# Clustered token embedding, decay-memory attention and a 64-expert feed-forward layer

A Trainium2 kernel in raw Bass, and a series of changes to it. Each change is traced through the code, then its result is given.

The kernel takes eight sequences of 512 tokens through a clustered embedding, a decay-memory attention block and a feed-forward layer whose experts are handled as 33 pairs. Preparatory loops do the early steps of sequences 0 and 1 and the late steps of sequence 0. Then iteration b of `sequences` runs the pairs of sequence b, the late steps of b + 1 and the early steps of b + 2, at loop positions given by `DVE_AT`, `PE_AT`, `ACT_AT` and `POOL_AT`. For each pair TensorE fills `bank_g` and `bank_u`, ScalarE, VectorE and Pool build the `hid` slot, and TensorE accumulates the result in `bank_y`, which ScalarE copies to `ffn_t` for a final transpose, addition and store. Every engine has its own instruction stream, and counted semaphores order them.

## The inputs

The reference program's inputs, by name, type and shape:

~~~text
x: int32 [8, 512]
L0_tok_fine_embed_w: float32 [25000, 64]
L0_tok_coarse_embed_w: float32 [64, 64]
L0_tok_loc_to_cluster_w: float32 [64, 25000]
L0_tok_loc_to_cluster_b: float32 [64]
L0_attn_basis: float32 [128, 128]
L0_attn_q_coeffs: float32 [128, 128]
L0_attn_k_coeffs: float32 [128, 128]
L0_attn_v_coeffs: float32 [128, 128]
L0_attn_o_coeffs: float32 [128, 128]
L0_attn_decay_logit: float32 []
L0_attn_mem_out_scale: float32 []
L0_attn_read_coeffs: float32 [128, 128]
L0_attn_write_coeffs: float32 [128, 128]
L0_attn_channel_mix: float32 [128, 128]
L0_attn_bias: float32 [128]
L0_attn_op_out_scale: float32 []
L0_attn_mem_scale: float32 [1]
L0_attn_op_scale: float32 [1]
L0_ffn_router_w: float32 [64, 128]
L0_ffn_bias: float32 [64]
L0_ffn_shared_w_gate: float32 [2, 64, 128]
L0_ffn_shared_w_up: float32 [2, 64, 128]
L0_ffn_shared_w_down: float32 [2, 128, 64]
L0_ffn_w_gate: float32 [64, 64, 128]
L0_ffn_w_up: float32 [64, 64, 128]
L0_ffn_w_down: float32 [64, 128, 64]
~~~

## The kernel

This version passes the check below. Parts that the changes do not touch are left out, as marked.

~~~python
from contextlib import ExitStack
import concourse.bass as bass
from concourse import mybir
F32 = mybir.dt.float32
F32R = mybir.dt.float32r
I32 = mybir.dt.int32
ALU = mybir.AluOpType
ACT = mybir.ActivationFunctionType
AX = mybir.AxisListType
P = 128
BATCHES, SEQ = 8, 512
TILES = SEQ // P
HALF = 64
CLUSTERS = 64
D = 128
C = 128
EXPERTS, F, TOP = 64, 64, 6
SHARED = 2
CAPACITY = int(BATCHES * SEQ * TOP * 2.0 / EXPERTS)
ROUTED_PAIRS = EXPERTS // 2
PAIRS = ROUTED_PAIRS + SHARED // 2
RMS_EPS, LN_EPS, GATE_EPS = 1.1920929e-07, 1e-05, 1e-09
SENTINEL = 2.0
RING = 6
GATE_RING = 4
LAG = 4
SPLIT_LAG, SPLIT_RING = 2, 2
SPLITS = PAIRS // 2
DOWN_HI_AT, DOWN_LO_AT = 10, PAIRS + 1
GATHER_AT = (1, 2, 3, 4)
DVE_AT = dict(xn=0, xn_lo=2, x1=5, xn_dec=5, y_lo=4, scores=6, state=6, x2=8, result=10, logits=9, xn2=11, exp_sum=12,
              h=15, bn1=16, h2=17, bn3=17, mv1=18, x3=19, x3_lo=21, router=24, prob=26, top=27, chosen=28, gates=29,
              taken=31)
PE_AT = dict(xn_t=1, y=3, z_scores=5, state=6, mem=7, out=8, exp_t=11, xn2_t=12, vals=13, coarse=14, op=16, x3_t=20,
             router=23, gates_t=30)
ACT_AT = dict(xn_hi=2, y_hi=4, z=6, ffn_t=5, squares=9, squares2=10, cluster_exp=10, exp_t=12, xn2_t=13, vals=14,
              x3_hi=21, router_exp=24)
POOL_AT = dict(inv2=10, hx=12, inv3=18, inv1=20)
STORE_AT = 14
SQUARES = ("basis", "q", "k", "v", "o", "read", "write", "mix")
PREP = ("qk_in", "vo_in", "qk_t", "vo_t", "read_e", "read_s", "ones", "above", "mask_t", "powers_t", "to_end")
CHUNK = 11
CHUNKS = (("gate", 0, "hid0", None, -20, 3),
          ("up", 0, "rows", None, -20, 10),
          ("gate", CHUNK, "hid1", None, 3, 14),
          ("up", CHUNK, "later", None, 5, 14),
          ("gate", 2 * CHUNK, "own0", None, 5, PAIRS + 6),
          ("up", 2 * CHUNK, "own1", None, 7, PAIRS + 9))
CHUNK_OF = {(n, p0): k for k, (n, p0, *_) in enumerate(CHUNKS)}
SHIFT = 3
AHEAD = 2
def build(nc, ids, table, coarse_w, square_w, small_cols, small_rows, gate_t, up_t, down_t, out):
    ctx = ExitStack()
    with ctx:
        def sb(name, shape, dt=F32):
            return ctx.enter_context(nc.sbuf_tensor(name, shape, dt))
        sems = {}
        def sem(name):
            if name not in sems:
                sems[name] = ctx.enter_context(nc.semaphore(name))
            return sems[name]
# ... lines 62 to 86 left out
        w_down = sb("w_down", [P, PAIRS, P])
        down_hi = sb("down_hi", [P, SPLITS, P], F32R)
        down_lo = sb("down_lo", [P, SPLITS, P], F32R)
        ident = sb("ident", [P, P])
        decay_full = sb("decay_full", [P, P])
        decay_mask = sb("decay_mask", [P, P])
        decay_out = sb("decay_out", [P, P])
        decay_cols = sb("decay_cols", [P, 2])
        sig = sb("sig", [P, 1])
        mem_mul = sb("mem_mul", [P, 1])
        op_mul = sb("op_mul", [P, 1])
        neg_half = sb("neg_half", [P, 2 * TILES])
        ones_row = sb("ones_row", [EXPERTS, SEQ])
        qk_hi = sb("qk_hi", [P, P], F32R)
        qk_lo = sb("qk_lo", [P, P], F32R)
        vo_y_hi = sb("vo_y_hi", [P, (1 + TILES) * P], F32R)
        vo_y_lo = sb("vo_y_lo", [P, (1 + TILES) * P], F32R)
        read_stat = sb("read_stat", [P, 4])
        read_mix = sb("read_mix", [P, P])
# ... lines 106 to 153 left out
        def staging(b):
            return b.rearrange("p r s -> p (r s)")[:, 0:CHUNK * P].rearrange("p (c d) -> p c d", c=CHUNK)
# ... lines 156 to 158 left out
        gates_dram = nc.dram_tensor("gates_dram", (BATCHES, EXPERTS, SEQ), F32, kind="Internal").ap()
        def bank(name):
            return ctx.enter_context(nc.psum_tensor(name, [P, 512], F32))
# ... lines 162 to 165 left out
        def tiles(b):
            return b[:, :].rearrange("p (t d) -> p t d", t=TILES)
        def z_scores(k):
            return bank_f[k][:, :].rearrange("p (t j d) -> p t j d", t=2, j=2)
        def slot(par, p):
            return (p + PAIRS * par) % RING
        def odd_pairs(w):
            return w[:, 0:2 * SPLITS, :].rearrange("p (j k) d -> p j k d", k=2)[:, :, 1, :]
        def is_split(p):
            return p % 2 == 1
        def split_count(b, p):
            return SPLITS * b + p // 2 + 1
        def over(col, n):
            return col.unsqueeze(2).to_broadcast([P, TILES, n])
        out_v = out.rearrange("b (t p) d -> b p t d", p=P)
        block = ctx.enter_context(nc.Block())
        def alone(eng, name):
            eng.sem_inc(sem(name), 1)
        def wait(eng, name, value):
            if value <= 0:
                return
            eng.wait_ge(sem(name), value)
        def sequences(eng, one):
            for b in range(BATCHES):
                one(b, b % 2, b < BATCHES - 1, b < BATCHES - 2)
        def staging_free(eng, buffer):
            for k, c in enumerate(CHUNKS):
                if c[2] == buffer:
                    eng.wait_ge(sem(f"split_lo{k}"), 1)
        def split_lo(dve, at):
            for k, (n, p0, buffer, _, _, lo_at) in enumerate(CHUNKS):
                if lo_at == at:
                    dve.wait_ge(sem(f"split_hi{k}"), 1)
                    dve.tensor_tensor(w_lo[n][:, p0:p0 + CHUNK, :], raw[buffer],
                                      w_hi[n][:, p0:p0 + CHUNK, :].bitcast(F32), ALU.subtract)\
                       .then_inc(sem(f"split_lo{k}"), 1)
            if at == DOWN_LO_AT:
                dve.wait_ge(sem("down_hi"), 1)
                dve.tensor_tensor(down_lo[:, :, :], odd_pairs(w_down), down_hi[:, :, :].bitcast(F32), ALU.subtract)\
                   .then_inc(sem("down_lo"), 1)
        def gate_row_loads(sp, b, r):
# ... lines 207 to 216 left out
            for k in range(2):
                sp.dma_start(gate_rows[k * F:(k + 1) * F, row, :],
                             src[k:k + 1, :].to_broadcast([F, SEQ])).then_inc(sem(f"gate_rows{row}"), 16)
        def sync_sequence(sp, b, par, late, early):
            for p in range(PAIRS):
                if p:
                    gate_row_loads(sp, b, p - 1)
                if p == STORE_AT and b:
                    store(sp, b - 1)
            if late:
                store_gates(sp, b + 1)
        def store_gates(sp, b):
            sp.wait_ge(sem("gates_t"), b + 1)
            sp.dma_start(gates_dram[b], gates_t[:, :]).then_inc(sem("gates_stored"), 16)
        def store(sp, b):
            sp.wait_ge(sem("result"), b + 1)
            sp.dma_start(out_v[b], result[:, :, :]).then_inc(sem("stored"), 16)
        @block.sync
        def _(sp):
            sp.dma_start(idx[:, :], ids).then_inc(sem("idx"), 16)
            sp.dma_start(rows[:, :], small_rows.to_broadcast([P, CLUSTERS + EXPERTS + 5])).then_inc(sem("rows"), 16)
            sp.dma_start(squares, square_w).then_inc(sem("squares"), 16)
            sp.dma_start(cols[:, :], small_cols).then_inc(sem("cols"), 16)
            sp.dma_start(coarse_sb[:, :], coarse_w).then_inc(sem("coarse_w"), 16)
            sources = {"gate": gate_t, "up": up_t}
            sp.wait_ge(sem("gathered0"), 16 * TILES)
            for k, (n, p0, buffer, before, _, _) in enumerate(CHUNKS):
                if before is not None:
                    sp.wait_ge(sem(f"split_lo{before}"), 1)
                sp.dma_start(raw[buffer], sources[n][:, p0:p0 + CHUNK, :]).then_inc(sem(f"raw{k}"), 16)
            for p0 in range(0, PAIRS, CHUNK):
                sp.dma_start(w_down[:, p0:p0 + CHUNK, :], down_t[:, p0:p0 + CHUNK, :]).then_inc(sem("w_down"), 16)
            store_gates(sp, 0)
            sequences(sp, lambda *a: sync_sequence(sp, *a))
            store(sp, BATCHES - 1)
            sp.wait_ge(sem("stored"), 16 * BATCHES + 16)
            sp.wait_ge(sem("gates_stored"), 16 * BATCHES)
        def pe_late(pe, b, par, p, early):
            f0, f1 = bank_f
            if p == PE_AT["xn_t"]:
                pe.wait_ge(sem("xn"), b + 1)
                wait(pe, "gates_t", b)
                for t in range(TILES):
                    last = pe.transpose(f0[:, t * P:t * P + P], xn[:, t, :], ident[:, :])
                last.then_inc(sem("pe_xn_t"), 1)
# ... lines 262 to 296 left out
            if p == PE_AT["xn2_t"]:
                pe.wait_ge(sem("xn2"), b + 1)
                wait(pe, "result", b - 1)
                for t in range(TILES):
                    last = pe.transpose(f0[:, t * P:t * P + P], xn2[:, t, :], ident[:, :])
                last.then_inc(sem("pe_xn2_t"), 1)
            if p == PE_AT["vals"]:
                pe.wait_ge(sem("xn2_t"), b + 1)
                if early:
                    pe.wait_ge(sem("exp_t"), b + 2)
                pe.matmul(f1[:, :], read_mix[:, :], xn2_t[:, :], start=True, stop=True).then_inc(sem("pe_vals"), 1)
            if p == PE_AT["op"]:
# ... lines 309 to 332 left out
        def pe_early(pe, b, p, banks=bank_f):
            f0, f1 = banks
            if p == PE_AT["exp_t"]:
                pe.wait_ge(sem("cluster_exp"), b + 1)
                wait(pe, "x2", b)
                alone(pe, "pe_passed")
                for t in range(TILES):
                    last = pe.transpose(f1[0:CLUSTERS, t * P:t * P + P], lg[:, t, :], ident[:, :])
                last.then_inc(sem("pe_exp_t"), 1)
            if p == PE_AT["coarse"]:
                pe.wait_ge(sem("exp_t"), b + 1)
                for t in range(TILES):
                    last = pe.matmul(f0[:, t * HALF:t * HALF + HALF], lge_t[:, t * P:t * P + P], coarse_sb[:, :],
                                     start=(t == 0), stop=(t == TILES - 1), skip_group_check=True)
                last.then_inc(sem("pe_coarse"), 1)
        def down(pe, b, par, p):
            q = PAIRS * b + p
            if b == 0 and p == 0:
                pe.wait_ge(sem("w_down"), 16 * (PAIRS // CHUNK))
                pe.wait_ge(sem("h"), 2)
            y = bank_y[par][:, :]
            if is_split(p):
                if b == 0 and p == 1:
                    pe.wait_ge(sem("down_lo"), 1)
                k, j = (p // 2) % SPLIT_RING, p // 2
                pe.wait_ge(sem("hid_hi"), split_count(b, p))
                pe.matmul(y, down_hi[:, j, :], hid_hi[:, k, :], start=False, stop=False)
                pe.matmul(y, down_lo[:, j, :], hid_hi[:, k, :], start=False, stop=False)
                pe.wait_ge(sem("hid_lo"), split_count(b, p))
                pe.matmul(y, down_hi[:, j, :], hid_lo[:, k, :], start=False, stop=False).then_inc(sem("down_done"), 1)
            else:
                pe.wait_ge(sem("gated"), q + 1)
                pe.matmul(y, w_down[:, p, :], hid[:, slot(par, p), :], start=(p == 0),
                          stop=(p == PAIRS - 1)).then_inc(sem("down_done"), 1)
        def gate_up(pe, b, par, p):
            q = PAIRS * b + p
            if b == 0 and p % CHUNK == 0:
                for n in ("gate", "up"):
                    pe.wait_ge(sem(f"split_lo{CHUNK_OF[n, p]}"), 1)
            ring = (p + par) % 2
            for name, banks, freed in (("gate", bank_g, "silu"), ("up", bank_u, "up_used")):
                wait(pe, freed, q - 1)
                o = banks[ring][:, :]
                pe.matmul(o, w_hi[name][:, p, :], x3_hi[par][:, :], start=True, stop=False)
                pe.matmul(o, w_lo[name][:, p, :], x3_hi[par][:, :], start=False, stop=False)
                pe.matmul(o, w_hi[name][:, p, :], x3_lo[par][:, :], start=False,
                          stop=True).then_inc(sem("pe_" + name), 1)
        def pe_out(pe, b):
            pe.wait_ge(sem("ffn_t"), b + 1)
            for t in range(TILES):
                last = pe.transpose(bank_f[0][:, t * P:t * P + P], ffn_t[:, t * P:t * P + P], ident[:, :])
            last.then_inc(sem("pe_out"), 1)
        def pe_sequence(pe, b, par, late, early):
            first = b == 0
            for p in range(PAIRS):
                if p >= AHEAD or not first:
                    gate_up(pe, b, par, p)
                if p >= LAG:
                    down(pe, b, par, p - LAG)
                elif not first:
                    down(pe, b - 1, 1 - par, p - LAG + PAIRS)
                if p == PE_AT["out"] and not first:
                    pe_out(pe, b - 1)
                if late:
                    pe_late(pe, b + 1, 1 - par, p, early)
                if early:
                    pe_early(pe, b + 2, p)
        @block.tensor
        def _(pe):
            f0, f1 = bank_f
            pe.wait_ge(sem("squares"), 16)
            pe.matmul(f0[:, 0:P], small_w["q"][:, :], small_w["k"][:, :], start=True, stop=True)
            pe.matmul(f0[:, P:2 * P], small_w["v"][:, :], small_w["o"][:, :], start=True, stop=True,
                      skip_group_check=True)
            pe.matmul(f0[:, 2 * P:3 * P], small_w["read"][:, :], basis[:, :], start=True, stop=True,
                      skip_group_check=True)
            pe.matmul(f0[:, 3 * P:4 * P], small_w["write"][:, :], basis[:, :], start=True, stop=True,
                      skip_group_check=True).then_inc(sem("pe_prep"), 1)
            pe.wait_ge(sem("ident"), 2)
            pe.wait_ge(sem("powers"), 3)
            pe.transpose(bank_g[0][:, 0:P], mask_t[:, :], ident[:, :])
            pe.matmul(bank_g[0][:, P:2 * P], to_end[:, :], ident[:, :], start=True, stop=True, skip_group_check=True)
            pe.matmul(bank_g[0][:, 2 * P:2 * P + 1], powers_t[:, :], ident[:, 0:1], start=True, stop=True,
                      skip_group_check=True).then_inc(sem("pe_powers"), 1)
            pe.wait_ge(sem("prep1"), 1)
            pe.matmul(f1[:, 0:P], qk_in[:, :], basis[:, :], start=True, stop=True)
            pe.matmul(f1[:, P:2 * P], vo_in[:, :], basis[:, :], start=True, stop=True,
                      skip_group_check=True).then_inc(sem("pe_prep"), 1)
            pe.wait_ge(sem("coarse_w"), 16)
            for p in range(PAIRS):
                pe_early(pe, 0, p, bank_y)
            pe.wait_ge(sem("prep2"), 1)
            pe.matmul(f0[:, 0:P], qk_t[:, :], basis[:, :], start=True, stop=True, skip_group_check=True)
            pe.matmul(f0[:, P:2 * P], vo_t[:, :], basis[:, :], start=True, stop=True, skip_group_check=True)
            pe.matmul(f0[:, 2 * P:3 * P], read_s[:, :], small_w["mix"][:, :], start=True, stop=True,
                      skip_group_check=True).then_inc(sem("pe_prep"), 1)
            pe.wait_ge(sem("prep3"), 1)
            pe.wait_ge(sem("cols"), 16)
            for p in range(PAIRS):
                if p == PE_AT["gates_t"]:
                    pe.wait_ge(sem("x3_hi"), 1)
                    pe.wait_ge(sem("x3_lo"), 1)
                    for k in range(AHEAD):
                        gate_up(pe, 0, 0, k)
                pe_late(pe, 0, 0, p, False)
                pe_early(pe, 1, p - SHIFT, bank_y)
            sequences(pe, lambda *a: pe_sequence(pe, *a))
            last = BATCHES - 1
            for p in range(PAIRS - LAG, PAIRS):
                down(pe, last, 1, p)
            pe_out(pe, last)
        def act_late(act, b, par, p):
            f0, f1 = bank_f
            if p == ACT_AT["xn_hi"]:
                act.wait_ge(sem("pe_xn_t"), b + 1)
                act.activation(xn_hi[par][:, :], f0[:, :], ACT.Copy).then_inc(sem("xn_hi"), 1)
            if p == ACT_AT["y_hi"]:
                act.wait_ge(sem("pe_y"), b + 1)
                act.activation(vo_y_hi[:, P:], f1[:, :], ACT.Copy).then_inc(sem("y_hi"), 1)
            if p == ACT_AT["z"]:
                act.wait_ge(sem("pe_z_scores"), b + 1)
                for k in range(2):
                    act.activation(z[:, 2 * k:2 * k + 2, :], z_scores(k)[:, :, 0, :], ACT.Copy).then_inc(sem("z"), 1)
            if p in (ACT_AT["squares"], ACT_AT["squares2"]):
                first = 0 if p == ACT_AT["squares"] else TILES // 2
                act.wait_ge(sem("x2"), b + 1)
                for t in range(first, first + TILES // 2):
                    act.activation(x2_sq[:, t, :], x2[:, t, :], ACT.Square,
                                   accum_out=ss2[:, t:t + 1]).then_inc(sem("x2_squares"), 1)
            if p == ACT_AT["xn2_t"]:
                act.wait_ge(sem("pe_xn2_t"), b + 1)
                act.activation(xn2_t[:, :], f0[:, :], ACT.Copy).then_inc(sem("xn2_t"), 1)
            if p == ACT_AT["vals"]:
                act.wait_ge(sem("pe_vals"), b + 1)
                act.activation(vals[:, :], f1[:, :], ACT.Gelu, bias=bias_col[:, 0:1]).then_inc(sem("vals"), 1)
            if p == ACT_AT["x3_hi"]:
                act.wait_ge(sem("pe_x3_t"), b + 1)
                act.activation(x3_t[:, :], f1[:, :], ACT.Copy).then_inc(sem("x3_t"), 1)
                act.activation(x3_hi[par][:, :], f1[:, :], ACT.Copy).then_inc(sem("x3_hi"), 1)
            if p == ACT_AT["router_exp"]:
                act.wait_ge(sem("router_logits"), b + 1)
                act.activation(rl[:, :, :], rl[:, :, :], ACT.Exp).then_inc(sem("router_exp"), 1)
        def act_early(act, b, p, banks=bank_f):
            if p == ACT_AT["cluster_exp"]:
                act.wait_ge(sem("cluster_logits"), b + 1)
                act.activation(lg[:, :, :], lg[:, :, :], ACT.Exp).then_inc(sem("cluster_exp"), 1)
            if p == ACT_AT["exp_t"]:
                act.wait_ge(sem("pe_exp_t"), b + 1)
                act.activation(lge_t, banks[1][0:CLUSTERS, :], ACT.Copy).then_inc(sem("exp_t"), 1)
        def act_silu(act, b, par, p):
            q = PAIRS * b + p
            act.wait_ge(sem("pe_gate"), q + 1)
            if b == 0 and p in (0, RING // 2):
                staging_free(act, "hid1" if p else "hid0")
            wait(act, "down_done", q - RING + 1)
            act.activation(hid[:, slot(par, p), :], bank_g[(p + par) % 2][:, :], ACT.Silu).then_inc(sem("silu"), 1)
        def act_hi(act, b, par, p):
            q = PAIRS * b + p
            act.wait_ge(sem("gated"), q + 1)
            wait(act, "down_done", q - 2 * SPLIT_RING + 1)
            act.activation(hid_hi[:, (p // 2) % SPLIT_RING, :], hid[:, slot(par, p), :], ACT.Copy)\
               .then_inc(sem("hid_hi"), 1)
        def act_copy_out(act, b, par):
            act.wait_ge(sem("down_done"), PAIRS * b + PAIRS)
            act.activation(ffn_t, bank_y[par][:, :], ACT.Copy).then_inc(sem("ffn_t"), 1)
        def act_sequence(act, b, par, late, early):
            first = b == 0
            for p in range(PAIRS):
                if p == ACT_AT["ffn_t"] and not first:
                    act_copy_out(act, b - 1, 1 - par)
                if late:
                    act_late(act, b + 1, 1 - par, p)
                if early:
                    act_early(act, b + 2, p)
                if first:
                    split_hi(act, PAIRS + p)
                act_silu(act, b, par, p)
                if p >= SPLIT_LAG and is_split(p - SPLIT_LAG):
                    act_hi(act, b, par, p - SPLIT_LAG)
                elif not first and p < SPLIT_LAG and is_split(p - SPLIT_LAG + PAIRS):
                    act_hi(act, b - 1, 1 - par, p - SPLIT_LAG + PAIRS)
        def split_hi(act, at):
            for k, (n, p0, buffer, _, hi_at, _) in enumerate(CHUNKS):
                if hi_at == at:
                    act.wait_ge(sem(f"raw{k}"), 16)
                    act.activation(w_hi[n][:, p0:p0 + CHUNK, :], raw[buffer], ACT.Copy).then_inc(sem(f"split_hi{k}"), 1)
        @block.scalar
        def _(act):
            act.wait_ge(sem("rows"), 16)
            act.activation(sig[:, :], scalars[:, 0:1], ACT.Sigmoid).then_inc(sem("sigmoid"), 1)
            act.wait_ge(sem("read_shifted"), 1)
            act.activation(read_e[:, :], read_s[:, :], ACT.Exp, accum_out=read_stat[:, 1:2])\
               .then_inc(sem("read_exp"), 1)
            for p in range(PAIRS):
                act_early(act, 0, p, bank_y)
                split_hi(act, p - PAIRS)
            for p in range(PAIRS):
                act_late(act, 0, 0, p)
                act_early(act, 1, p - SHIFT, bank_y)
                split_hi(act, p)
                if p == DOWN_HI_AT:
                    act.wait_ge(sem("w_down"), 16 * (PAIRS // CHUNK))
                    act.activation(down_hi[:, :, :], odd_pairs(w_down), ACT.Copy).then_inc(sem("down_hi"), 1)
            sequences(act, lambda *a: act_sequence(act, *a))
            last = BATCHES - 1
            for p in range(PAIRS - SPLIT_LAG, PAIRS):
                if is_split(p):
                    act_hi(act, last, 1, p)
            act_copy_out(act, last, 1)
        def dve_late(dve, b, par, p):
            f0, f1 = bank_f
            if p == DVE_AT["xn"]:
                dve.wait_ge(sem("inv1"), b + 1)
                for t in range(TILES):
                    last = dve.tensor_scalar(xn[:, t, :], emb[par][:, t, :], mv1[:, t, 0:1], inv1[:, 1, t:t + 1],
                                             ALU.subtract, ALU.mult)
                last.then_inc(sem("xn"), 1)
            if p == DVE_AT["x1"]:
# ... lines 551 to 575 left out
            if p == DVE_AT["state"]:
# ... lines 577 to 579 left out
                for k, c in enumerate(range(TILES - 3, -1, -1)):
                    dve.wait_ge(sem("state_part"), (TILES - 2) * b + k + 1)
                    dve.scalar_tensor_tensor(state[:, c, :], state[:, c + 1, :], decay_cols[:, 1:2],
                                             f0[:, c * P:c * P + P], ALU.mult, ALU.add)\
                       .then_inc(sem("state_part" if c else "state"), 1)
            if p == DVE_AT["x2"]:
                dve.wait_ge(sem("pe_mem"), b + 1)
                dve.wait_ge(sem("x1"), b + 1)
                dve.scalar_tensor_tensor(x2[:, :, :], tiles(f1), mem_mul[:, 0:1], x1[:, :, :], ALU.mult, ALU.add)\
                   .then_inc(sem("x2"), 1)
            if p == DVE_AT["xn2"]:
                dve.wait_ge(sem("inv2"), b + 1)
                for t in range(TILES):
                    last = dve.tensor_scalar(xn2[:, t, :], x2[:, t, :], inv2[:, t:t + 1], None, ALU.mult)
                last.then_inc(sem("xn2"), 1)
            if p == DVE_AT["h2"]:
                dve.wait_ge(sem("pe_op"), b + 1)
# ... lines 597 to 676 left out
        def dve_early(dve, b, par, p, use, banks=bank_f):
            e = emb[par]
            if p == DVE_AT["logits"]:
                dve.wait_ge(sem(f"gathered{par}"), 16 * TILES * use)
                dve.tensor_tensor(lg[:, :, :], e[:, :, HALF:D],
                                  cluster_b_row[:, :].unsqueeze(1).to_broadcast([P, TILES, CLUSTERS]),
                                  ALU.add).then_inc(sem("lg"), 1)
                dve.wait_ge(sem("lg"), b + 1)
                dve.tensor_reduce(soft[:, 0, :], lg[:, :, :], AX.X, ALU.max).then_inc(sem("lg_max"), 1)
                dve.wait_ge(sem("lg_max"), b + 1)
                dve.tensor_tensor(lg[:, :, :], lg[:, :, :], over(soft[:, 0, :], CLUSTERS), ALU.subtract)\
                   .then_inc(sem("cluster_logits"), 1)
            if p == DVE_AT["exp_sum"]:
                dve.wait_ge(sem("cluster_exp"), b + 1)
                dve.tensor_reduce(soft[:, 1, :], lg[:, :, :], AX.X, ALU.add).then_inc(sem("lg_sum"), 1)
                dve.wait_ge(sem("lg_sum"), b + 1)
                dve.reciprocal(soft[:, 2, :], soft[:, 1, :]).then_inc(sem("lg_inv"), 1)
            if p == DVE_AT["h"]:
                dve.wait_ge(sem("pe_coarse"), b + 1)
                dve.wait_ge(sem("lg_inv"), b + 1)
                dve.tensor_tensor(e[:, :, HALF:D], banks[0][:, 0:TILES * HALF].rearrange("p (t d) -> p t d", t=TILES),
                                  over(soft[:, 2, :], HALF), ALU.mult).then_inc(sem("h"), 1)
            if p == DVE_AT["bn1"]:
                dve.wait_ge(sem("h"), b + 1)
                for t in range(TILES):
                    dve.bn_stats(bn1[:, t, :], e[:, t, :]).then_inc(sem("bn1"), 1)
            if p == DVE_AT["mv1"]:
                dve.wait_ge(sem("bn1"), TILES * b + TILES)
                alone(dve, "dve_passed")
                for t in range(TILES):
                    last = dve.bn_aggr(mv1[:, t, :], bn1[:, t, :])
                last.then_inc(sem("mv1"), 1)
                dve.wait_ge(sem("mv1"), b + 1)
                dve.tensor_scalar(var1[:, 0, :], mv1[:, :, 1], LN_EPS, None, ALU.add)
                dve.tensor_scalar(var1[:, 1, :], mv1[:, :, 1], 1.0 + RMS_EPS, RMS_EPS * LN_EPS, ALU.mult, ALU.add)\
                   .then_inc(sem("var1"), 1)
        def dve_up(dve, b, par, p):
            q = PAIRS * b + p
            dve.wait_ge(sem("silu"), q + 1)
            dve.wait_ge(sem("pe_up"), q + 1)
            s = slot(par, p)
            dve.tensor_tensor(hid[:, s, :], hid[:, s, :], bank_u[(p + par) % 2][:, :], ALU.mult)\
               .then_inc(sem("up_used"), 1)
        def dve_lo(dve, b, par, p):
            k = (p // 2) % SPLIT_RING
            dve.wait_ge(sem("hid_hi"), split_count(b, p))
            dve.tensor_tensor(hid_lo[:, k, :], hid[:, slot(par, p), :], hid_hi[:, k, :].bitcast(F32), ALU.subtract)\
               .then_inc(sem("hid_lo"), 1)
        def dve_out(dve, b, par):
            dve.wait_ge(sem("pe_out"), b + 1)
            dve.wait_ge(sem("stored"), 16 * b + 16)
            dve.tensor_tensor(result[:, :, :], tiles(bank_f[0]), h2[par][:, :, :], ALU.add).then_inc(sem("result"), 1)
        def dve_sequence(dve, b, par, late, early):
            first = b == 0
            for p in range(PAIRS):
                if p == DVE_AT["result"] and not first:
                    dve_out(dve, b - 1, 1 - par)
                if late:
                    dve_late(dve, b + 1, 1 - par, p)
                if early:
                    dve_early(dve, b + 2, par, p, b // 2 + 2)
                if first:
                    split_lo(dve, PAIRS + p)
                dve_up(dve, b, par, p)
                if p >= SPLIT_LAG and is_split(p - SPLIT_LAG):
                    dve_lo(dve, b, par, p - SPLIT_LAG)
                elif not first and p < SPLIT_LAG and is_split(p - SPLIT_LAG + PAIRS):
                    dve_lo(dve, b - 1, 1 - par, p - SPLIT_LAG + PAIRS)
        @block.vector
        def _(dve):
            dve.sem_inc(sem("stored"), 16)
            dve.memset(ones_row[:, :], 1.0).then_inc(sem("ones"), 1)
            dve.memset(ones[:, :], 1.0).then_inc(sem("ones"), 1)
            dve.memset(prob[:, :, 0:2], SENTINEL).then_inc(sem("sentinel"), 1)
            dve.wait_ge(sem("sigmoid"), 1)
            dve.wait_ge(sem("ones"), 2)
            dve.tensor_scalar(decay_full[:, :], ones[:, :], sig[:, 0:1], None, ALU.mult).then_inc(sem("decay_full"), 1)
            dve.wait_ge(sem("decay_full"), 1)
            dve.wait_ge(sem("above"), 2)
            dve.wait_ge(sem("ident"), 2)
            dve.tensor_tensor_scan(mask_t[:, :], decay_full[:, :], above[:, :], 0.0, ALU.mult, ALU.add)\
                .then_inc(sem("powers"), 1)
            dve.tensor_tensor_scan(powers_t[:, :], decay_full[:, :], ident[:, :], 0.0, ALU.mult, ALU.add)\
                .then_inc(sem("powers"), 1)
            dve.wait_ge(sem("powers"), 2)
            dve.tensor_scalar(to_end[:, :], ones[:, :], powers_t[:, P - 1:P], None, ALU.mult).then_inc(sem("powers"), 1)
            dve.wait_ge(sem("pe_prep"), 1)
            dve.tensor_reduce(read_stat[:, 0:1], bank_f[0][:, 2 * P:3 * P], AX.X, ALU.max).then_inc(sem("read_max"), 1)
            dve.tensor_copy(qk_in[:, :], bank_f[0][:, 0:P])
            dve.tensor_copy(vo_in[:, :], bank_f[0][:, P:2 * P])
            dve.tensor_copy(write_w[:, :], bank_f[0][:, 3 * P:4 * P]).then_inc(sem("prep1"), 1)
            dve.wait_ge(sem("read_max"), 1)
            dve.tensor_scalar(read_s[:, :], bank_f[0][:, 2 * P:3 * P], read_stat[:, 0:1], None, ALU.subtract)\
               .then_inc(sem("read_shifted"), 1)
            for p in range(PAIRS):
                dve_early(dve, 0, 0, p, 1, bank_y)
                if p == DVE_AT["logits"]:
# ... lines 774 to 778 left out
                    dve.wait_ge(sem("read_inv"), 1)
                    dve.tensor_scalar(read_s[:, :], read_e[:, :], read_stat[:, 2:3], None, ALU.mult).then_inc(sem("prep2"), 1)
                if p == DVE_AT["mv1"]:
                    dve.wait_ge(sem("pe_prep"), 3)
                    dve.tensor_copy(qk_hi[:, :], bank_f[0][:, 0:P])
                    dve.tensor_copy(vo_y_hi[:, 0:P], bank_f[0][:, P:2 * P]).then_inc(sem("weights_hi"), 1)
                    dve.wait_ge(sem("weights_hi"), 1)
                    dve.tensor_tensor(qk_lo[:, :], bank_f[0][:, 0:P], qk_hi[:, :].bitcast(F32), ALU.subtract)
                    dve.tensor_tensor(vo_y_lo[:, 0:P], bank_f[0][:, P:2 * P], vo_y_hi[:, 0:P].bitcast(F32), ALU.subtract)
                    dve.tensor_copy(read_mix[:, :], bank_f[0][:, 2 * P:3 * P]).then_inc(sem("prep3"), 1)
                    dve.wait_ge(sem("rows"), 16)
                    dve.tensor_tensor(mem_mul[:, :], scalars[:, 1:2], scalars[:, 3:4], ALU.mult).then_inc(sem("muls"), 1)
                    dve.tensor_tensor(op_mul[:, :], scalars[:, 2:3], scalars[:, 4:5], ALU.mult).then_inc(sem("muls"), 1)
                    dve.wait_ge(sem("sentinel"), 1)
                    dve.wait_ge(sem("muls"), 2)
                    dve.wait_ge(sem("pe_powers"), 1)
                    dve.tensor_copy(decay_mask[:, :], bank_g[0][:, 0:P])
                    dve.tensor_copy(decay_out[:, :], bank_g[0][:, P:2 * P]).then_inc(sem("decays"), 1)
                    dve.tensor_copy(decay_cols[:, 0:1], bank_g[0][:, 2 * P:2 * P + 1]).then_inc(sem("decays"), 1)
                    dve.wait_ge(sem("decays"), 2)
                    dve.tensor_tensor(decay_cols[:, 1:2], decay_out[:, 0:1], decay_full[:, 0:1], ALU.mult)\
                        .then_inc(sem("decays"), 1)
            dve.wait_ge(sem("decays"), 3)
            for p in range(PAIRS):
                dve_late(dve, 0, 0, p)
                dve_early(dve, 1, 1, p - SHIFT, 1, bank_y)
                split_lo(dve, p)
            sequences(dve, lambda *a: dve_sequence(dve, *a))
            last = BATCHES - 1
            for p in range(PAIRS - SPLIT_LAG, PAIRS):
                if is_split(p):
                    dve_lo(dve, last, 1, p)
            dve_out(dve, last, 1)
        def gather(pool, b, par, t):
            at = idx[:, b * TILES + t:b * TILES + t + 1]
            if t == 0:
                wait(pool, "hx", b - 1)
                alone(pool, "pool_passed")
            pool.indirect_dma_start(emb[par][:, t, :], None, table[:, :],
                                    bass.IndirectOffsetOnAxis(ap=at, axis=0)).then_inc(sem(f"gathered{par}"), 16)
        def pool_late(pool, b, par, p):
            if p == POOL_AT["inv2"]:
                pool.wait_ge(sem("x2_squares"), TILES * b + TILES)
                alone(pool, "pool_passed")
                pool.tensor_scalar(ms2[:, :], ss2[:, :], 1.0 / D, RMS_EPS, ALU.mult, ALU.add).then_inc(sem("ms2"), 1)
                pool.wait_ge(sem("ms2"), b + 1)
                pool.tensor_tensor(inv2[:, :], ms2[:, :], neg_half[:, 0:TILES], ALU.pow).then_inc(sem("inv2"), 1)
            if p == POOL_AT["hx"]:
                pool.wait_ge(sem("x2"), b + 1)
                pool.tensor_tensor(hx[:, :, :], emb[par][:, :, :], x2[:, :, :], ALU.add).then_inc(sem("hx"), 1)
            if p == POOL_AT["inv3"]:
                pool.wait_ge(sem("var3"), b + 1)
                pool.tensor_tensor(inv3[:, :], var3[:, :], neg_half[:, 0:TILES], ALU.pow).then_inc(sem("inv3"), 1)
        def pool_early(pool, b, p):
            if p == POOL_AT["inv1"]:
                pool.wait_ge(sem("var1"), b + 1)
                pool.tensor_tensor(inv1[:, :, :], var1[:, :, :], neg_half[:, :].rearrange("p (k t) -> p k t", k=2),
                                   ALU.pow).then_inc(sem("inv1"), 1)
        def pool_sequence(pool, b, par, late, early):
            for p in range(PAIRS):
                if late:
                    pool_late(pool, b + 1, 1 - par, p)
                if early:
                    pool_early(pool, b + 2, p)
                    if p in GATHER_AT:
                        gather(pool, b + 2, par, GATHER_AT.index(p))
                q = PAIRS * b + p
                s = slot(par, p)
                pool.wait_ge(sem("up_used"), q + 1)
                if p:
                    row, uses = (p - 1) % GATE_RING, ROUTED_PAIRS // GATE_RING
                    pool.wait_ge(sem(f"gate_rows{row}"), 32 * uses * b + 32 * ((p - 1) // GATE_RING + 1))
                    pool.tensor_tensor(hid[:, s, :], hid[:, s, :], gate_rows[:, row, :], ALU.mult)\
                        .then_inc(sem("gated"), 1)
                else:
                    alone(pool, "pool_passed")
                    pool.tensor_scalar(hid[:, s, :], hid[:, s, :], 1.0 / SHARED, None, ALU.mult)\
                        .then_inc(sem("gated"), 1)
        @block.gpsimd
        def _(pool):
            pool.memset(ident[:, :], 0.0).then_inc(sem("ident"), 1)
            pool.wait_ge(sem("ident"), 1)
            pool.affine_select(out=ident[:, :], in_=ident[:, :], compare_op=ALU.not_equal, fill=1.0,
                               base=0, pattern=[[-1, P]], channel_multiplier=1).then_inc(sem("ident"), 1)
            pool.memset(neg_half[:, :], -0.5).then_inc(sem("halves"), 1)
            pool.memset(above[:, :], 0.0).then_inc(sem("above"), 1)
            pool.wait_ge(sem("above"), 1)
            pool.affine_select(out=above[:, :], in_=above[:, :], compare_op=ALU.not_equal, fill=1.0,
                               base=1, pattern=[[-1, P]], channel_multiplier=1).then_inc(sem("above"), 1)
            pool.wait_ge(sem("idx"), 16)
            for t in range(TILES):
                gather(pool, 0, 0, t)
            pool.wait_ge(sem("halves"), 1)
            for t in range(TILES):
                gather(pool, 1, 1, t)
            for p in range(PAIRS):
                pool_early(pool, 0, p)
            for p in range(PAIRS):
                pool_late(pool, 0, 0, p)
                pool_early(pool, 1, p - SHIFT)
            sequences(pool, lambda *a: pool_sequence(pool, *a))
def kernel(x, L0_tok_fine_embed_w, L0_tok_coarse_embed_w, L0_tok_loc_to_cluster_w, L0_tok_loc_to_cluster_b,
           L0_attn_basis, L0_attn_q_coeffs, L0_attn_k_coeffs, L0_attn_v_coeffs, L0_attn_o_coeffs,
           L0_attn_decay_logit, L0_attn_mem_out_scale, L0_attn_read_coeffs, L0_attn_write_coeffs,
           L0_attn_channel_mix, L0_attn_bias, L0_attn_op_out_scale, L0_attn_mem_scale, L0_attn_op_scale,
           L0_ffn_router_w, L0_ffn_bias, L0_ffn_shared_w_gate, L0_ffn_shared_w_up, L0_ffn_shared_w_down,
           L0_ffn_w_gate, L0_ffn_w_up, L0_ffn_w_down):
    import numpy as np
    import concourse.bacc as bacc
    from concourse.bass_utils import run_bass_kernel_spmd as run
    def a(v):
        return np.asarray(v)
    def in_rows(routed, shared):
        both = np.concatenate([a(shared), a(routed)], axis=0)
        return both.transpose(2, 0, 1).reshape(D, PAIRS, 2 * F)
    def down_rows(routed, shared):
        both = np.concatenate([a(shared), a(routed)], axis=0)
        return both.reshape(PAIRS, 2, D, F).transpose(1, 3, 0, 2).reshape(2 * F, PAIRS, D)
    laid_out = {
        "ids": a(x).reshape(BATCHES * TILES, P).T,
        "table": np.concatenate([a(L0_tok_fine_embed_w), a(L0_tok_loc_to_cluster_w).T], axis=1),
        "coarse_w": a(L0_tok_coarse_embed_w),
        "square_w": np.concatenate([
            a(L0_attn_basis).T, a(L0_attn_q_coeffs), a(L0_attn_k_coeffs), a(L0_attn_v_coeffs), a(L0_attn_o_coeffs),
            a(L0_attn_read_coeffs).T, a(L0_attn_write_coeffs).T, a(L0_attn_channel_mix)], axis=1),
        "small_cols": np.concatenate([a(L0_ffn_router_w).T, a(L0_attn_bias).reshape(C, 1)], axis=1),
        "small_rows": np.concatenate([
            a(v).reshape(1, -1) for v in (L0_tok_loc_to_cluster_b, L0_ffn_bias, L0_attn_decay_logit,
                                          L0_attn_mem_out_scale, L0_attn_op_out_scale, L0_attn_mem_scale,
                                          L0_attn_op_scale)], axis=1),
        "gate_t": in_rows(L0_ffn_w_gate, L0_ffn_shared_w_gate),
        "up_t": in_rows(L0_ffn_w_up, L0_ffn_shared_w_up),
        "down_t": down_rows(L0_ffn_w_down, L0_ffn_shared_w_down),
    }
    nc = bacc.Bacc("TRN2", target_bir_lowering=False, num_devices=1)
    arrays, args = {}, []
    for name, v in laid_out.items():
        v = np.ascontiguousarray(v)
        arrays[name + "_dram"] = v
        args.append(nc.dram_tensor(name + "_dram", v.shape, mybir.dt.from_np(v.dtype), kind="ExternalInput").ap())
    args.append(nc.dram_tensor("out_dram", (BATCHES, SEQ, D), F32, kind="ExternalOutput").ap())
    build(nc, *args)
    return run(nc, [arrays], core_ids=[0]).results[0]["out_dram"]
~~~

## The check

Each version is built for the chip and then run in the instruction-level simulator with its race detector on. The run must end, and the outputs must be finite and agree with the reference within bounds. A version can fail by a data race (a PSUM bank conflict among them), a semaphore race, a deadlock, NaN or inf, wrong values, a read of memory that it has not written, or a refusal by the build. The simulator fills memory that was never written with NaN and refuses most reads of bytes that still belong to an earlier tile.

## Change 1, to the kernel above

This one passes the check and is taken as given; some later changes start from it.

~~~diff
--- before.py
+++ after.py
@@ -47,7 +47,7 @@
           ("gate", 2 * CHUNK, "own0", None, 5, PAIRS + 6),
           ("up", 2 * CHUNK, "own1", None, 7, PAIRS + 9))
 CHUNK_OF = {(n, p0): k for k, (n, p0, *_) in enumerate(CHUNKS)}
-SHIFT = 3
+SHIFT = 6
 AHEAD = 2
 def build(nc, ids, table, coarse_w, square_w, small_cols, small_rows, gate_t, up_t, down_t, out):
     ctx = ExitStack()
@@ -93,6 +93,7 @@
         decay_out = sb("decay_out", [P, P])
         decay_cols = sb("decay_cols", [P, 2])
         sig = sb("sig", [P, 1])
+        gelu_sig = sb("gelu_sig", [P, 1])
         mem_mul = sb("mem_mul", [P, 1])
         op_mul = sb("op_mul", [P, 1])
         neg_half = sb("neg_half", [P, 2 * TILES])
@@ -248,8 +249,11 @@
                 sp.dma_start(w_down[:, p0:p0 + CHUNK, :], down_t[:, p0:p0 + CHUNK, :]).then_inc(sem("w_down"), 16)
             store_gates(sp, 0)
             sequences(sp, lambda *a: sync_sequence(sp, *a))
-            store(sp, BATCHES - 1)
-            sp.wait_ge(sem("stored"), 16 * BATCHES + 16)
+            for k in range(2):
+                sp.wait_ge(sem("result_half"), k + 1)
+                sp.dma_start(out_v[BATCHES - 1][:, 2 * k:2 * k + 2, :], result[:, 2 * k:2 * k + 2, :])\
+                  .then_inc(sem("stored"), 16)
+            sp.wait_ge(sem("stored"), 16 * (BATCHES + 1) + 16)
             sp.wait_ge(sem("gates_stored"), 16 * BATCHES)
         def pe_late(pe, b, par, p, early):
             f0, f1 = bank_f
@@ -440,7 +444,11 @@
             last = BATCHES - 1
             for p in range(PAIRS - LAG, PAIRS):
                 down(pe, last, 1, p)
-            pe_out(pe, last)
+            for k in range(2):
+                pe.wait_ge(sem("ffn_half"), k + 1)
+                for t in (2 * k, 2 * k + 1):
+                    done = pe.transpose(bank_f[k][:, t * P:t * P + P], ffn_t[:, t * P:t * P + P], ident[:, :])
+                done.then_inc(sem("out_half"), 1)
         def act_late(act, b, par, p):
             f0, f1 = bank_f
             if p == ACT_AT["xn_hi"]:
@@ -538,7 +546,10 @@
             for p in range(PAIRS - SPLIT_LAG, PAIRS):
                 if is_split(p):
                     act_hi(act, last, 1, p)
-            act_copy_out(act, last, 1)
+            act.wait_ge(sem("down_done"), PAIRS * BATCHES)
+            for k in range(2):
+                c = slice(k * SEQ // 2, (k + 1) * SEQ // 2)
+                act.activation(ffn_t[:, c], bank_y[1][:, c], ACT.Copy).then_inc(sem("ffn_half"), 1)
         def dve_late(dve, b, par, p):
             f0, f1 = bank_f
             if p == DVE_AT["xn"]:
@@ -808,7 +819,11 @@
             for p in range(PAIRS - SPLIT_LAG, PAIRS):
                 if is_split(p):
                     dve_lo(dve, last, 1, p)
-            dve_out(dve, last, 1)
+            dve.wait_ge(sem("stored"), 16 * BATCHES)
+            for k in range(2):
+                dve.wait_ge(sem("out_half"), k + 1)
+                dve.tensor_tensor(result[:, 2 * k:2 * k + 2, :], tiles(bank_f[k])[:, 2 * k:2 * k + 2, :],
+                                  h2[1][:, 2 * k:2 * k + 2, :], ALU.add).then_inc(sem("result_half"), 1)
         def gather(pool, b, par, t):
             at = idx[:, b * TILES + t:b * TILES + t + 1]
             if t == 0:
~~~

## Change 2, on top of change 1

~~~diff
--- before.py
+++ after.py
@@ -445,7 +445,7 @@
             for p in range(PAIRS - LAG, PAIRS):
                 down(pe, last, 1, p)
             for k in range(2):
-                pe.wait_ge(sem("ffn_half"), k + 1)
+                pe.wait_ge(sem(f"ffn_half{k}"), 1)
                 for t in (2 * k, 2 * k + 1):
                     done = pe.transpose(bank_f[k][:, t * P:t * P + P], ffn_t[:, t * P:t * P + P], ident[:, :])
                 done.then_inc(sem("out_half"), 1)
@@ -541,15 +541,15 @@
                 if p == DOWN_HI_AT:
                     act.wait_ge(sem("w_down"), 16 * (PAIRS // CHUNK))
                     act.activation(down_hi[:, :, :], odd_pairs(w_down), ACT.Copy).then_inc(sem("down_hi"), 1)
+                    act.wait_ge(sem("sigmoid"), 1)
+                    act.activation(gelu_sig[:, :], sig[:, :], ACT.Gelu)
             sequences(act, lambda *a: act_sequence(act, *a))
             last = BATCHES - 1
             for p in range(PAIRS - SPLIT_LAG, PAIRS):
                 if is_split(p):
                     act_hi(act, last, 1, p)
             act.wait_ge(sem("down_done"), PAIRS * BATCHES)
-            for k in range(2):
-                c = slice(k * SEQ // 2, (k + 1) * SEQ // 2)
-                act.activation(ffn_t[:, c], bank_y[1][:, c], ACT.Copy).then_inc(sem("ffn_half"), 1)
+            act.activation(ffn_t[:, 0:SEQ // 2], bank_y[1][:, 0:SEQ // 2], ACT.Copy).then_inc(sem("ffn_half0"), 1)
         def dve_late(dve, b, par, p):
             f0, f1 = bank_f
             if p == DVE_AT["xn"]:
@@ -819,6 +819,8 @@
             for p in range(PAIRS - SPLIT_LAG, PAIRS):
                 if is_split(p):
                     dve_lo(dve, last, 1, p)
+            dve.wait_ge(sem("down_done"), PAIRS * BATCHES)
+            dve.tensor_copy(ffn_t[:, SEQ // 2:], bank_y[1][:, SEQ // 2:]).then_inc(sem("ffn_half1"), 1)
             dve.wait_ge(sem("stored"), 16 * BATCHES)
             for k in range(2):
                 dve.wait_ge(sem("out_half"), k + 1)
~~~

VectorE takes over copying the second half of `ffn_t`, each half gets its own semaphore, and a `Gelu` of `sig` into `gelu_sig` is added on ScalarE. Two things are to be checked: whether the ScalarE and VectorE reads of `bank_y[1]` after `down_done` are kept from colliding, and whether VectorE's write to `ffn_t` comes after all earlier uses of those bytes.

ScalarE waits `down_done` at `PAIRS * BATCHES` = 264 and reads `bank_y[1][:, 0:SEQ // 2]`. VectorE waits the same count and reads `bank_y[1][:, SEQ // 2:]`. Both reads cover partitions 0 to 127, and the 512 fp32 columns are a single 2 KiB bank. The 264th increment releases both engines. ScalarE does not wait on `ffn_half1`, and before its copy VectorE does not wait on `ffn_half0` or anything else raised after ScalarE's copy.

The Trainium skill's PSUM page says two different engines may not access one bank in the same 32-partition quadrant at once, two reads on disjoint columns included, and that the hardware does not arbitrate. Nothing orders these two reads of `bank_y[1]`, so they conflict, and on the chip this is a real collision that can corrupt the data read.

The earlier use of `ffn_t` is sequence 6: `act_copy_out` writes it and `pe_out(pe, 6)` transposes it at p = 8 of iteration 7. Those transposes precede pair 32's matmul on TensorE, whose matmuls complete in program order, so 264 covers them. The write to `ffn_t` is ordered; the bank reads are not.

Verdict: it fails with a data race.

Result: the version failed with a data race.

~~~text
PsumBankConflict: PSUM bank conflict (core 0): Activation READ(bank_y1) and the earlier DVE READ(bank_y1) both use PSUM bank 5, partitions 0-31, and nothing orders them: the earlier instruction is DVE instruction #1041 and engine Activation is only synchronized with DVE instructions through #1040. Two engines may not access one 2048-byte PSUM bank within the same 32-partition quadrant at the same time, reads included and whether or not their bytes overlap (here partitions 0-127 on DVE and 0-127 on Activation): the bank is one single-ported RAM per partition and the hardware does not arbitrate. On trn2 the NEFF runs to completion and NRT reports TRAINIUM_NC_ERROR_TYPE_PSUM_COLLISION (NRT_EXEC_COMPLETED_WITH_ERR, code 1004), a colliding read can return corrupted data and a colliding Activation or DVE write is mostly dropped; measured for every pairing of a PE write, an Activation read or write and a DVE read or write in one block, clean across quadrants and across banks. Order the two with a semaphore wait, or put them on different banks. (neuron-cc's scheduler fences such pairs, in a pass concourse does not run; Tile serializes the accesses to each PSUM bank.)
[cut]
~~~

## Change 3, to the kernel above

~~~diff
--- before.py
+++ after.py
@@ -824,7 +824,7 @@
                 pool.wait_ge(sem("ms2"), b + 1)
                 pool.tensor_tensor(inv2[:, :], ms2[:, :], neg_half[:, 0:TILES], ALU.pow).then_inc(sem("inv2"), 1)
             if p == POOL_AT["hx"]:
-                pool.wait_ge(sem("x2"), b + 1)
+                pool.wait_ge(sem("x2" if b else "xn2"), b + 1)
                 pool.tensor_tensor(hx[:, :, :], emb[par][:, :, :], x2[:, :, :], ALU.add).then_inc(sem("hx"), 1)
             if p == POOL_AT["inv3"]:
                 pool.wait_ge(sem("var3"), b + 1)
@@ -840,7 +840,7 @@
                     pool_late(pool, b + 1, 1 - par, p)
                 if early:
                     pool_early(pool, b + 2, p)
-                    if p in GATHER_AT:
+                    if p in GATHER_AT and b:
                         gather(pool, b + 2, par, GATHER_AT.index(p))
                 q = PAIRS * b + p
                 s = slot(par, p)
@@ -876,6 +876,8 @@
             for p in range(PAIRS):
                 pool_late(pool, 0, 0, p)
                 pool_early(pool, 1, p - SHIFT)
+            for t in range(TILES):
+                gather(pool, 2, 0, t)
             sequences(pool, lambda *a: pool_sequence(pool, *a))
 def kernel(x, L0_tok_fine_embed_w, L0_tok_coarse_embed_w, L0_tok_loc_to_cluster_w, L0_tok_loc_to_cluster_b,
            L0_attn_basis, L0_attn_q_coeffs, L0_attn_k_coeffs, L0_attn_v_coeffs, L0_attn_o_coeffs,
~~~

The gathers for sequence 2 move ahead of `sequences` on the Pool queue, and the first `hx` waits on `xn2` instead of `x2`. Two things are to be checked: whether every read of `emb[0]` for sequence 0 is finished before `gather(pool, 2, 0, t)` overwrites it, and whether the wait on `xn2` can be met at that point and covers the write of `x2`.

`gather` at t = 0 waits `hx` at b - 1 = 1, raised by Pool's own read of `emb[0]`; t = 1 to 3 follow that wait on the same queue. VectorE's printed reads for sequence 0 are `logits` and `bn1` in the first loop and `xn` at position 0 of the second. Before the moved gathers Pool has also passed sequence 1's `inv1` at 20 + 3 = 23, which waits `var1` at 2. VectorE raises that at 18 + 3 = 21, behind all those reads and behind the `x1` step at 5. No printed line reads sequence 0's `emb[0]` after that.

`p in GATHER_AT and b` skips iteration 0, so sequence 2 is gathered once. `gathered0` reaches 64 + 64 = 128, which `dve_early` asks for with `use` = 2.

For the first `hx`, VectorE writes `x2` at 8, ScalarE's squares wait on `x2`, Pool's `inv2` at 10 waits `x2_squares` at 4, VectorE's `xn2` at 11 waits `inv2` at 1, and Pool's `hx` at 12 waits `xn2` at 1. `inv2` precedes `hx` on Pool, so the wait can be met. The same chain puts the write of `x2` before it.

Verdict: it passes the check.

Result: the version passed the check.

## Change 4, on top of change 1

This one passes the check and is taken as given; a later change starts from it.

~~~diff
--- before.py
+++ after.py
@@ -26,7 +26,7 @@
 LAG = 4
 SPLIT_LAG, SPLIT_RING = 2, 2
 SPLITS = PAIRS // 2
-DOWN_HI_AT, DOWN_LO_AT = 10, PAIRS + 1
+DOWN_HI_AT, DOWN_LO_AT = 10, 14
 GATHER_AT = (1, 2, 3, 4)
 DVE_AT = dict(xn=0, xn_lo=2, x1=5, xn_dec=5, y_lo=4, scores=6, state=6, x2=8, result=10, logits=9, xn2=11, exp_sum=12,
               h=15, bn1=16, h2=17, bn3=17, mv1=18, x3=19, x3_lo=21, router=24, prob=26, top=27, chosen=28, gates=29,
@@ -41,14 +41,16 @@
 PREP = ("qk_in", "vo_in", "qk_t", "vo_t", "read_e", "read_s", "ones", "above", "mask_t", "powers_t", "to_end")
 CHUNK = 11
 CHUNKS = (("gate", 0, "hid0", None, -20, 3),
-          ("up", 0, "rows", None, -20, 10),
-          ("gate", CHUNK, "hid1", None, 3, 14),
-          ("up", CHUNK, "later", None, 5, 14),
-          ("gate", 2 * CHUNK, "own0", None, 5, PAIRS + 6),
-          ("up", 2 * CHUNK, "own1", None, 7, PAIRS + 9))
+          ("up", 0, "rows", None, -20, 7),
+          ("gate", CHUNK, "hid1", None, 3, 10),
+          ("up", CHUNK, "later", None, 5, PAIRS + 5),
+          ("gate", 2 * CHUNK, "own0", None, 5, PAIRS + 9),
+          ("up", 2 * CHUNK, "own1", None, 7, PAIRS + 12))
 CHUNK_OF = {(n, p0): k for k, (n, p0, *_) in enumerate(CHUNKS)}
 SHIFT = 6
-AHEAD = 2
+AHEAD = 3
+WARM = {1: 8, 3: 12, 5: 9, 6: 7, 7: 36, 12: 3, 13: 4, 17: 24, PE_AT["gates_t"]: 6}
+WARM_START, WARM_PREP, WARM_EXP, WARM_COARSE, WARM_GATES = 20, (2, 9), 4, 26, 20
 def build(nc, ids, table, coarse_w, square_w, small_cols, small_rows, gate_t, up_t, down_t, out):
     ctx = ExitStack()
     with ctx:
@@ -401,9 +403,14 @@
                     pe_late(pe, b + 1, 1 - par, p, early)
                 if early:
                     pe_early(pe, b + 2, p)
+        def warm(pe, bank, count):
+            for _ in range(count):
+                pe.transpose(bank[:, 0:P], ident[:, :], ident[:, :])
         @block.tensor
         def _(pe):
             f0, f1 = bank_f
+            pe.wait_ge(sem("ident"), 2)
+            warm(pe, bank_u[1], WARM_START)
             pe.wait_ge(sem("squares"), 16)
             pe.matmul(f0[:, 0:P], small_w["q"][:, :], small_w["k"][:, :], start=True, stop=True)
             pe.matmul(f0[:, P:2 * P], small_w["v"][:, :], small_w["o"][:, :], start=True, stop=True,
@@ -412,34 +419,42 @@
                       skip_group_check=True)
             pe.matmul(f0[:, 3 * P:4 * P], small_w["write"][:, :], basis[:, :], start=True, stop=True,
                       skip_group_check=True).then_inc(sem("pe_prep"), 1)
-            pe.wait_ge(sem("ident"), 2)
             pe.wait_ge(sem("powers"), 3)
             pe.transpose(bank_g[0][:, 0:P], mask_t[:, :], ident[:, :])
             pe.matmul(bank_g[0][:, P:2 * P], to_end[:, :], ident[:, :], start=True, stop=True, skip_group_check=True)
             pe.matmul(bank_g[0][:, 2 * P:2 * P + 1], powers_t[:, :], ident[:, 0:1], start=True, stop=True,
                       skip_group_check=True).then_inc(sem("pe_powers"), 1)
+            warm(pe, bank_u[1], WARM_PREP[0])
             pe.wait_ge(sem("prep1"), 1)
             pe.matmul(f1[:, 0:P], qk_in[:, :], basis[:, :], start=True, stop=True)
             pe.matmul(f1[:, P:2 * P], vo_in[:, :], basis[:, :], start=True, stop=True,
                       skip_group_check=True).then_inc(sem("pe_prep"), 1)
+            warm(pe, bank_u[1], WARM_PREP[1])
             pe.wait_ge(sem("coarse_w"), 16)
             for p in range(PAIRS):
                 pe_early(pe, 0, p, bank_y)
+                if p == PE_AT["exp_t"]:
+                    warm(pe, bank_u[1], WARM_EXP)
             pe.wait_ge(sem("prep2"), 1)
             pe.matmul(f0[:, 0:P], qk_t[:, :], basis[:, :], start=True, stop=True, skip_group_check=True)
             pe.matmul(f0[:, P:2 * P], vo_t[:, :], basis[:, :], start=True, stop=True, skip_group_check=True)
             pe.matmul(f0[:, 2 * P:3 * P], read_s[:, :], small_w["mix"][:, :], start=True, stop=True,
                       skip_group_check=True).then_inc(sem("pe_prep"), 1)
+            warm(pe, bank_u[1], WARM_COARSE)
             pe.wait_ge(sem("prep3"), 1)
             pe.wait_ge(sem("cols"), 16)
             for p in range(PAIRS):
                 if p == PE_AT["gates_t"]:
                     pe.wait_ge(sem("x3_hi"), 1)
                     pe.wait_ge(sem("x3_lo"), 1)
-                    for k in range(AHEAD):
+                    for k in range(AHEAD - 1):
                         gate_up(pe, 0, 0, k)
+                    warm(pe, bank_y[1], WARM_GATES)
                 pe_late(pe, 0, 0, p, False)
+                if p == PE_AT["gates_t"]:
+                    gate_up(pe, 0, 0, AHEAD - 1)
                 pe_early(pe, 1, p - SHIFT, bank_y)
+                warm(pe, bank_y[1] if p >= PE_AT["gates_t"] else bank_u[1], WARM.get(p, 0))
             sequences(pe, lambda *a: pe_sequence(pe, *a))
             last = BATCHES - 1
             for p in range(PAIRS - LAG, PAIRS):
@@ -541,6 +556,8 @@
                 if p == DOWN_HI_AT:
                     act.wait_ge(sem("w_down"), 16 * (PAIRS // CHUNK))
                     act.activation(down_hi[:, :, :], odd_pairs(w_down), ACT.Copy).then_inc(sem("down_hi"), 1)
+                    act.wait_ge(sem("sigmoid"), 1)
+                    act.activation(gelu_sig[:, :], sig[:, :], ACT.Gelu)
             sequences(act, lambda *a: act_sequence(act, *a))
             last = BATCHES - 1
             for p in range(PAIRS - SPLIT_LAG, PAIRS):
@@ -748,7 +765,8 @@
                     dve_early(dve, b + 2, par, p, b // 2 + 2)
                 if first:
                     split_lo(dve, PAIRS + p)
-                dve_up(dve, b, par, p)
+                if p >= AHEAD - 1 or not first:
+                    dve_up(dve, b, par, p)
                 if p >= SPLIT_LAG and is_split(p - SPLIT_LAG):
                     dve_lo(dve, b, par, p - SPLIT_LAG)
                 elif not first and p < SPLIT_LAG and is_split(p - SPLIT_LAG + PAIRS):
@@ -811,7 +829,11 @@
                         .then_inc(sem("decays"), 1)
             dve.wait_ge(sem("decays"), 3)
             for p in range(PAIRS):
+                if p == DVE_AT["taken"]:
+                    dve_up(dve, 0, 0, 0)
                 dve_late(dve, 0, 0, p)
+                if p == DVE_AT["taken"]:
+                    dve_up(dve, 0, 0, 1)
                 dve_early(dve, 1, 1, p - SHIFT, 1, bank_y)
                 split_lo(dve, p)
             sequences(dve, lambda *a: dve_sequence(dve, *a))
~~~

## Change 5, on top of change 4

~~~diff
--- before.py
+++ after.py
@@ -433,14 +433,11 @@
             pe.wait_ge(sem("coarse_w"), 16)
             for p in range(PAIRS):
                 pe_early(pe, 0, p, bank_y)
-                if p == PE_AT["exp_t"]:
-                    warm(pe, bank_u[1], WARM_EXP)
             pe.wait_ge(sem("prep2"), 1)
             pe.matmul(f0[:, 0:P], qk_t[:, :], basis[:, :], start=True, stop=True, skip_group_check=True)
             pe.matmul(f0[:, P:2 * P], vo_t[:, :], basis[:, :], start=True, stop=True, skip_group_check=True)
             pe.matmul(f0[:, 2 * P:3 * P], read_s[:, :], small_w["mix"][:, :], start=True, stop=True,
                       skip_group_check=True).then_inc(sem("pe_prep"), 1)
-            warm(pe, bank_u[1], WARM_COARSE)
             pe.wait_ge(sem("prep3"), 1)
             pe.wait_ge(sem("cols"), 16)
             for p in range(PAIRS):
@@ -861,7 +858,7 @@
                 pool.wait_ge(sem("ms2"), b + 1)
                 pool.tensor_tensor(inv2[:, :], ms2[:, :], neg_half[:, 0:TILES], ALU.pow).then_inc(sem("inv2"), 1)
             if p == POOL_AT["hx"]:
-                pool.wait_ge(sem("x2"), b + 1)
+                pool.wait_ge(sem("x2" if b else "xn2"), b + 1)
                 pool.tensor_tensor(hx[:, :, :], emb[par][:, :, :], x2[:, :, :], ALU.add).then_inc(sem("hx"), 1)
             if p == POOL_AT["inv3"]:
                 pool.wait_ge(sem("var3"), b + 1)
@@ -877,7 +874,7 @@
                     pool_late(pool, b + 1, 1 - par, p)
                 if early:
                     pool_early(pool, b + 2, p)
-                    if p in GATHER_AT:
+                    if p in GATHER_AT and b:
                         gather(pool, b + 2, par, GATHER_AT.index(p))
                 q = PAIRS * b + p
                 s = slot(par, p)
@@ -913,6 +910,8 @@
             for p in range(PAIRS):
                 pool_late(pool, 0, 0, p)
                 pool_early(pool, 1, p - SHIFT)
+            for t in range(TILES):
+                gather(pool, 2, 0, t)
             sequences(pool, lambda *a: pool_sequence(pool, *a))
 def kernel(x, L0_tok_fine_embed_w, L0_tok_coarse_embed_w, L0_tok_loc_to_cluster_w, L0_tok_loc_to_cluster_b,
            L0_attn_basis, L0_attn_q_coeffs, L0_attn_k_coeffs, L0_attn_v_coeffs, L0_attn_o_coeffs,
~~~

Two `warm` calls are removed, the gathers for sequence 2 move ahead of `sequences`, and the first `hx` waits on `xn2` instead of `x2`. Two things are to be checked: whether the wait on `xn2` orders `hx` after the write of `x2` without a cycle through `inv2`, and whether all sequence 0 reads of `emb[0]` precede the moved `gather` calls.

`hx` stands at Pool position 12 and `inv2` at 10 on the same queue. `inv2` waits `x2_squares` at 4, which ScalarE raises after waiting `x2` at 1. VectorE's `xn2` at 11 waits `inv2` at 1 and then raises `xn2`. The order is `x2`, squares, `inv2`, `xn2`, `hx`. `inv2` does not wait on `hx`, so the new wait closes no circle, and reaching `xn2` 1 already implies `x2` 1.

The moved `gather` calls follow Pool's second loop. At t = 0 the count asked of `hx` is 2 - 1 = 1, so Pool's read of `emb[0]` is complete. That loop also holds sequence 1's `inv1` at 20 + 6 = 26, waiting `var1` at 2, which VectorE raises at 18 + 6 = 24. Sequence 0's `logits`, `bn1`, `xn` and the `x1` step at 5 stand earlier in VectorE's queue. No printed read of sequence 0's `emb[0]` remains. Iteration 0 skips its gathers, so `gathered0` still stands at 128 after sequence 2.

The two removed `warm` calls waited on nothing and incremented nothing. They wrote only `bank_u[1]`, whose first data comes from pair 1 at p = 30.

Verdict: it passes the check.

Result: the version passed the check.

## Change 6, to the kernel above

~~~diff
--- before.py
+++ after.py
@@ -26,7 +26,7 @@
 LAG = 4
 SPLIT_LAG, SPLIT_RING = 2, 2
 SPLITS = PAIRS // 2
-DOWN_HI_AT, DOWN_LO_AT = 10, PAIRS + 1
+DOWN_HI_AT, DOWN_LO_AT = 10, 14
 GATHER_AT = (1, 2, 3, 4)
 DVE_AT = dict(xn=0, xn_lo=2, x1=5, xn_dec=5, y_lo=4, scores=6, state=6, x2=8, result=10, logits=9, xn2=11, exp_sum=12,
               h=15, bn1=16, h2=17, bn3=17, mv1=18, x3=19, x3_lo=21, router=24, prob=26, top=27, chosen=28, gates=29,
@@ -41,14 +41,16 @@
 PREP = ("qk_in", "vo_in", "qk_t", "vo_t", "read_e", "read_s", "ones", "above", "mask_t", "powers_t", "to_end")
 CHUNK = 11
 CHUNKS = (("gate", 0, "hid0", None, -20, 3),
-          ("up", 0, "rows", None, -20, 10),
-          ("gate", CHUNK, "hid1", None, 3, 14),
-          ("up", CHUNK, "later", None, 5, 14),
-          ("gate", 2 * CHUNK, "own0", None, 5, PAIRS + 6),
-          ("up", 2 * CHUNK, "own1", None, 7, PAIRS + 9))
+          ("up", 0, "rows", None, -20, 7),
+          ("gate", CHUNK, "hid1", None, 3, 10),
+          ("up", CHUNK, "later", None, 5, PAIRS + 5),
+          ("gate", 2 * CHUNK, "own0", None, 5, PAIRS + 9),
+          ("up", 2 * CHUNK, "own1", None, 7, PAIRS + 12))
 CHUNK_OF = {(n, p0): k for k, (n, p0, *_) in enumerate(CHUNKS)}
-SHIFT = 3
-AHEAD = 2
+SHIFT = 6
+AHEAD = 3
+WARM = {1: 8, 3: 12, 5: 9, 6: 7, 7: 36, 12: 3, 13: 4, 17: 24, PE_AT["gates_t"]: 6}
+WARM_START, WARM_PREP, WARM_EXP, WARM_COARSE, WARM_GATES = 20, (2, 9), 4, 26, 20
 def build(nc, ids, table, coarse_w, square_w, small_cols, small_rows, gate_t, up_t, down_t, out):
     ctx = ExitStack()
     with ctx:
@@ -397,9 +399,14 @@
                     pe_late(pe, b + 1, 1 - par, p, early)
                 if early:
                     pe_early(pe, b + 2, p)
+        def warm(pe, bank, count):
+            for _ in range(count):
+                pe.transpose(bank[:, 0:P], ident[:, :], ident[:, :])
         @block.tensor
         def _(pe):
             f0, f1 = bank_f
+            pe.wait_ge(sem("ident"), 2)
+            warm(pe, bank_u[1], WARM_START)
             pe.wait_ge(sem("squares"), 16)
             pe.matmul(f0[:, 0:P], small_w["q"][:, :], small_w["k"][:, :], start=True, stop=True)
             pe.matmul(f0[:, P:2 * P], small_w["v"][:, :], small_w["o"][:, :], start=True, stop=True,
@@ -408,7 +415,6 @@
                       skip_group_check=True)
             pe.matmul(f0[:, 3 * P:4 * P], small_w["write"][:, :], basis[:, :], start=True, stop=True,
                       skip_group_check=True).then_inc(sem("pe_prep"), 1)
-            pe.wait_ge(sem("ident"), 2)
             pe.wait_ge(sem("powers"), 3)
             pe.transpose(bank_g[0][:, 0:P], mask_t[:, :], ident[:, :])
             pe.matmul(bank_g[0][:, P:2 * P], to_end[:, :], ident[:, :], start=True, stop=True, skip_group_check=True)
@@ -800,7 +806,11 @@
                         .then_inc(sem("decays"), 1)
             dve.wait_ge(sem("decays"), 3)
             for p in range(PAIRS):
+                if p == DVE_AT["taken"]:
+                    dve_up(dve, 0, 0, 0)
                 dve_late(dve, 0, 0, p)
+                if p == DVE_AT["taken"]:
+                    dve_up(dve, 0, 0, 1)
                 dve_early(dve, 1, 1, p - SHIFT, 1, bank_y)
                 split_lo(dve, p)
             sequences(dve, lambda *a: dve_sequence(dve, *a))
@@ -808,7 +818,11 @@
             for p in range(PAIRS - SPLIT_LAG, PAIRS):
                 if is_split(p):
                     dve_lo(dve, last, 1, p)
-            dve_out(dve, last, 1)
+            dve.wait_ge(sem("stored"), 16 * BATCHES)
+            for k in range(2):
+                dve.wait_ge(sem("out_half"), k + 1)
+                dve.tensor_tensor(result[:, 2 * k:2 * k + 2, :], tiles(bank_f[k])[:, 2 * k:2 * k + 2, :],
+                                  h2[1][:, 2 * k:2 * k + 2, :], ALU.add).then_inc(sem("result_half"), 1)
         def gather(pool, b, par, t):
             at = idx[:, b * TILES + t:b * TILES + t + 1]
             if t == 0:
~~~

Weight splits are rescheduled, `AHEAD` and `SHIFT` grow, `warm` transposes and two early `dve_up` calls are added, and the last `dve_out` becomes two half additions. Two things are to be checked: whether `out_half` and `result` receive every increment that VectorE's tail and the last `store` wait for, and whether `dve_up` multiplies each pair's `hid` slot exactly once.

TensorE's tail is still `pe_out(pe, last)`, which raises `pe_out`. No printed line raises `out_half`, so VectorE's tail would wait for 1 at 0. `result` would stop at 7, from `dve_out` of sequences 0 to 6, while `store(sp, BATCHES - 1)` asks for 8. That is a deadlock, but it lies behind all eight sequences.

VectorE calls `dve_up(dve, 0, 0, 0)` and `dve_up(dve, 0, 0, 1)` at position 31. `dve_sequence` still calls `dve_up(dve, b, par, p)` for every p, so iteration 0 repeats both. The first call is reachable: `silu` and `pe_up` reach 1 from pair 0, and its `up_used` 1 also lets pair 2's `gate_up` proceed.

That same `up_used` 1 releases Pool's `pool.tensor_scalar(hid[:, s, :], hid[:, s, :], 1.0 / SHARED, None, ALU.mult)` on slot 0. The repeated call waits only `silu` 1 and `pe_up` 1, both long met, and never `gated`. It reads and rewrites `hid` slot 0 with nothing ordering it against Pool's write. This race comes in iteration 0, well before the tail.

Verdict: it fails with a data race.

Result: the version failed with a data race.

~~~text
RaceCondition: Single-core race (core 0)
READ(hid) without proper synchronization with prior op WRITE(hid) which is Pool instruction #25, but this READ is only synchronized with Pool instructions through #24.
Prior Instruction I-8276 :  PL TensorScalarPtr out=[dt.float32@hid_set:[[3072, 128], [1, 512]]] in=[dt.float32@hid_set:[[3072, 128], [1, 512]], 0.5] op0=AluOpType.mult reverse0=False op1=AluOpType.bypass reverse1=False apply_transpose=False is_tensor_scalar_addr=False is_scalar_tensor_tensor=False is_tensor_tensor_scan=False negate_second_output=False  update:S[gated]++1
Current Instruction I-6278 : DVE TensorTensor wait:S[pe_up]>=1 out=[dt.float32@hid_set:[[3072, 128], [1, 512]]] in=[dt.float32@hid_set:[[3072, 128], [1, 512]], dt.float32@bank_u0_set:[[512, 128], [1, 512]]] op=AluOpType.mult  update:S[up_used]++1
~~~
